# A change to a kernel

A Trainium2 kernel in raw Bass. Each change is traced through the code before it is run; then its result is given, and at the end why.

## The inputs

From the reference program:

~~~python
kernel_name = 'mk_decoder_postln_d1_seqx_r8_2ddfc9'
~~~

The reference program's inputs, by name, type and shape:

~~~text
x: float32 [16, 128, 256]
ctx_2048: float32 [16, 128, 256]
mask_Bx1xSxS_fk0: float32 [16, 1, 128, 128]
L0_attn_Wqkv: float32 [768, 256]
L0_attn_bqkv: float32 [768]
L0_attn_Wo: float32 [256, 256]
L0_attn_bo: float32 [256]
L0_xattn_Wq: float32 [256, 256]
L0_xattn_Wk: float32 [256, 256]
L0_xattn_Wv: float32 [256, 256]
L0_xattn_Wo: float32 [256, 256]
L0_xattn_gate: float32 [1, 32, 1, 1]
L0_ffn_wq: float32 [256, 2048]
L0_ffn_bq: float32 [2048]
L0_ffn_wk: float32 [256, 2048]
L0_ffn_bk: float32 [2048]
L0_ffn_wv: float32 [256, 2048]
L0_ffn_bv: float32 [2048]
L0_ffn_wo: float32 [2048, 256]
L0_ffn_bo: float32 [256]
L0_ffn_ln1_w: float32 [256]
L0_ffn_ln1_b: float32 [256]
L0_ffn_ln2_w: float32 [256]
L0_ffn_ln2_b: float32 [256]
L0_ffn_w_gate: float32 [256, 4]
L0_ffn_we1: float32 [4, 256, 256]
L0_ffn_be1: float32 [4, 256]
L0_ffn_we2: float32 [4, 256, 256]
L0_ffn_be2: float32 [4, 256]
~~~

## The kernel

This version passes the check below. Parts that the changes do not touch are left out, as marked.

~~~python
from contextlib import ExitStack
import numpy as np
import concourse.bass as bass
from concourse import mybir
F32 = mybir.dt.float32
F32R = mybir.dt.float32r
BF16 = mybir.dt.bfloat16
ALU = mybir.AluOpType
ACT = mybir.ActivationFunctionType
AX = mybir.AxisListType
EPS = 1e-5
VIA = {False: lambda t, i: False, True: lambda t, i: False}
FMAX = 3.4028234663852886e38
NB, S, D = 16, 128, 256
PAIRS_Q = [0, 0, 0, 1, 1, 2]
PAIRS_K = [0, 1, 2, 0, 1, 0]
class Lane:
    def __init__(self):
        self.todo, self.cur, self.rest = [], None, 0
    def busy(self):
        return self.cur is not None or len(self.todo) > 0
    def tick(self, force=False):
        self.rest -= 1
        if self.rest > 0 and not force:
            return
        while self.cur is not None or self.todo:
            if self.cur is None:
                self.cur = self.todo.pop(0)()
            r = next(self.cur, 0)
            if r:
                self.rest = r
                return
            self.cur = None
class Prog:
    def __init__(self, nc, ctx):
        self.nc, self.ctx = nc, ctx
        self.q = {e: [] for e in ("pe", "dve", "act", "pool", "sp")}
        self.sems, self.count, self.seen = {}, {}, {}
    def sem(self, name):
        if name not in self.sems:
            self.sems[name] = self.ctx.enter_context(self.nc.semaphore(name))
            self.count[name] = 0
        return self.sems[name]
    def wait(self, eng, toks):
        for t in toks:
            if t is None:
                continue
            name, v = t
            if self.seen.get((eng, name), 0) < v:
                self.seen[(eng, name)] = v
                s = self.sem(name)
                self.q[eng].append(lambda e, s=s, v=v: e.wait_ge(s, v))
    def op(self, eng, fn, waits=(), inc=None, by=1):
        self.wait(eng, waits)
        if inc is None:
            self.q[eng].append(fn)
            return None
        s = self.sem(inc)
        self.count[inc] += by
        self.q[eng].append(lambda e: fn(e).then_inc(s, by))
        return (inc, self.count[inc])
    def dma(self, out, in_, waits, inc, eng="sp"):
        return self.op(eng, lambda e: e.dma_start(out, in_), waits, inc, 16)
    def emit(self):
        with self.nc.Block() as block:
            def run(name):
                def body(e):
                    for f in self.q[name]:
                        f(e)
                return body
            block.sync(run("sp"))
            block.gpsimd(run("pool"))
            block.scalar(run("act"))
            block.vector(run("dve"))
            block.tensor(run("pe"))
def mm3(P, out, lh, ll, rh, rl, waits, start, stop, inc=None, skip=False):
    tok = None
    for n, (a, b) in enumerate(((lh, rh), (lh, rl), (ll, rh))):
        tok = P.op("pe", lambda e, a=a, b=b, n=n: e.matmul(
            out, a, b, start=start and n == 0, stop=stop and n == 2, skip_group_check=skip),
            waits if n == 0 else (), inc if n == 2 else None)
    return tok
def program(nc, I, out, phases=4, nchunks=8):
    ctx = ExitStack()
    P = Prog(nc, ctx)
    def sb(name, shape, dt=F32, st=ctx):
        return st.enter_context(nc.sbuf_tensor(name, shape, dt))
    bank = [ctx.enter_context(nc.psum_tensor(f"bank{k}", [128, 512], F32)) for k in range(8)]
    free = [() for _ in range(8)]
    X = sb("X", [128, NB, D])
# ... lines 91 to 97 left out
    ve = sb("ve", [128, 8])
    rstd = sb("rstd", [128, 8])
    loads = [P.dma(ident[:, :], I["c_ident"], (), "ld_c"),
             P.dma(causal[:, :], I["c_causal"], (), "ld_c"),
             P.dma(causalT[:, :], I["c_causalT"], (), "ld_c")]
    t_c = loads[-1]
    xv = I["x"].rearrange("b p d -> p b d")
    t_x = [P.dma(X[:, 2 * c:2 * c + 2, :], xv[:, 2 * c:2 * c + 2, :], (), f"ld_x{c}") for c in range(8)]
    t_idb = P.op("dve", lambda e: e.tensor_copy(identb[:, :], ident[:, :]), [t_c], "k_dve")
    t_half = P.op("dve", lambda e: e.memset(mhalf[:, :], -0.5), (), "k_dve")
    xdone = {b: (t_x[b // 2],) for b in range(NB)}
    ln_n = [0]
    ln_free = [() for _ in range(8)]
    z_free = [()]
    def layernorm(src, srcw, dst, dstw, name):
        k = ln_n[0] % 8
        ln_n[0] += 1
        t = P.op("dve", lambda e: e.bn_stats(stat[:, k, :], src), [*srcw, *ln_free[k]], "ln_dve")
        t = P.op("dve", lambda e: e.bn_aggr(mv[:, k, :], stat[:, k, :]), [t], "ln_dve")
        t = P.op("dve", lambda e: e.tensor_scalar(ve[:, k:k + 1], mv[:, k, 1:2], EPS, None, ALU.add), [t], "ln_dve")
        t = P.op("pool", lambda e: e.tensor_tensor(rstd[:, k:k + 1], ve[:, k:k + 1], mhalf[:, 0:1], ALU.pow),
                 [t, t_half], "ln_pool")
        def last():
            t2 = P.op("dve", lambda e: e.tensor_scalar(dst, src, mv[:, k, 0:1], rstd[:, k:k + 1],
                                                       ALU.subtract, ALU.mult), [t, *dstw], name)
            ln_free[k] = (t2,)
            return t2
        return last
    st_ab = ExitStack()
    STK = sb("stk", [128, 320, 128], BF16, st_ab)
    VPOOL = sb("vpool", [128, 256, 32], F32, st_ab)
    XTh_ = [sb(f"XTh{i}", [128, 2, 256], F32R, st_ab) for i in range(2)]
    XTl_ = [sb(f"XTl{i}", [128, 2, 256], F32R, st_ab) for i in range(2)]
    ab = sb("ab", [128, 2, 256], F32, st_ab)
    tt = sb("tt", [128, 4, 256], F32, st_ab)
    y = sb("y", [128, 2, 256], F32, st_ab)
    z = sb("z", [128, D], F32, st_ab)
    PB = [sb(f"PB{i}", [128, 3, 2, 256], BF16, st_ab) for i in range(2)]
    PT = [sb(f"PT{i}", [128, 512], F32, st_ab) for i in range(3)]
    R = sb("R", [128, 256], F32, st_ab)
    ON = sb("ON", [128, 256], F32, st_ab)
    OS = sb("OS", [128, 256], F32, st_ab)
    OTh = sb("OTh", [128, 256], F32R, st_ab)
    OTl = sb("OTl", [128, 256], F32R, st_ab)
    sc = {"ab": (), "pb": [(), ()], "npb": 0, "y": (), "tt": (), "bank7": False, "ab_held": False}
    xt_free = [(), ()]
    pt_free = [() for _ in range(3)]
    smallf = {"R": (), "ON": (), "OT": (), "XB": ()}
    ahead_lane, split_lane, end_lane, shift_lane, init_lane = Lane(), Lane(), Lane(), Lane(), Lane()
    lanes = (ahead_lane, split_lane, end_lane, shift_lane, init_lane)
    xnext = {}
    pv_done = {}
    B_STACK = [(i + 3) % 5 for i in range(5)]
    B_VP = [("s", 0, 160), ("a", 0, 192), ("s", 1, 224), ("a", 1, 128), ("s", 2, 96), ("a", 2, 0), ("s", 3, 32), ("a", 3, 64)]
    def drain(which):
        while any(l.busy() for l in which):
            for l in which:
                l.tick(True)
    def small_layer(L, nd, nh, adapter, st):
        nI = nh // 8
        w = 32 // nI
        half = nd // 2
        NQ = 32 if adapter else 16
        KR = 128 if adapter else 99
        KS_ = 128 if adapter else 96
        kinds = ("s", "a") if adapter else ("s",)
        U = (2 if adapter else 1) * 2 * nI
        UU = 2 * nI
        NBUF = 5 if adapter else 10
        NVP = 4 if adapter else 10
        CH = 2
        NCH = nchunks
        nkt = 3 if adapter else 2
        tens = ("q", "k", "a")[:nkt]
        def s_(n, shape, dt=F32):
            return sb(L + "_" + n, shape, dt, st)
        Wh = s_("Wh", [128, 2, 1024], F32R)
        Wl = s_("Wl", [128, 2, 1024], F32R)
        if adapter:
            tabs = s_("tabs", [128, 3, 128])
        else:
            tabs = VPOOL[:, 224:248, :].rearrange("p (t a) b -> p t (a b)", t=6)
        if adapter:
            QS = [STK[:, 64 * j:64 * j + 32, :] for j in B_STACK]
            KS = [STK[:, 64 * j + 32:64 * j + 48, :] for j in B_STACK]
            AS = [STK[:, 64 * j + 48:64 * j + 64, :] for j in B_STACK]
            VP = {k: [None] * NVP for k in kinds}
            for k, i, o in B_VP:
                VP[k][i] = VPOOL[:, o:o + 32, :]
            Wst = [VPOOL[:, 160 + 32 * n:192 + 32 * n, :].rearrange("p a b -> p (a b)") for n in range(2)]
        else:
            QS = [STK[:, 32 * i:32 * i + 16, :] for i in range(NBUF)]
            KS = [STK[:, 32 * i + 16:32 * i + 32, :] for i in range(NBUF)]
            VP = {"s": [VPOOL[:, 16 * i:16 * i + 16, :] for i in range(NVP)]}
            AS = None
# ... lines 193 to 200 left out
        if adapter:
            CX = s_("CX", [128, 2, 256])
            MK = [s_(f"MK{i}", [128, 2, 128]) for i in range(2)]
            MT = [s_(f"MT{i}", [128, 2, 128]) for i in range(2)]
# ... lines 205 to 209 left out
        RW = {k: 3 * nd + (6 if adapter and k == "q" else 0) for k in tens}
        DR = {k: [nc.dram_tensor(f"{L}dr{k}{i}", [2, RW[k] * nh * 128], BF16, kind="Internal").ap()
                  for i in range(2)] for k in tens}
        DS = [nc.dram_tensor(f"{L}ds{i}", [len(kinds), 3 * nh, 128], BF16, kind="Internal").ap() for i in range(2)]
# ... lines 214 to 223 left out
        def split_weights():
            for n in range(2):
                ns = slice(n * 1024, n * 1024 + 1024)
                twh = P.op("act", lambda e, n=n, ns=ns: e.activation(Whf[:, ns], Wst[n], ACT.Copy), [tw], "w_act")
                twl = P.op("dve", lambda e, n=n, ns=ns: e.tensor_tensor(Wlf[:, ns], Wst[n], Whf[:, ns].bitcast(F32), ALU.subtract),
                           [twh], "w_dve")
            wtok[:] = [twh, twl]
            if adapter:
                wtok.append(P.op("act", lambda e: e.activation(tg[:, :], gt[:, :], ACT.Tanh), [tw_g], "w_act"))
# ... lines 233 to 252 left out
        def from_a(bufs):
            out_ = []
            for p in bufs:
                last = [b for b in range(2 * nchunks) if b % 10 == p]
                if last:
                    if ("A", "s", last[-1]) not in pv_done:
                        return None
                    out_.append(pv_done[("A", "s", last[-1])])
            return out_ + [wtok_a[1]]
        def init_stack(i):
            p = 2 * B_STACK[i]
            while from_a((p, p + 1)) is None:
                yield 1
            fr = from_a((p, p + 1))
            ts = [P.op("pool", lambda e, T=T: e.memset(T, 0.0), fr, "z_pool") for T in (QS[i], KS[i], AS[i])]
            yield 1
            for T, r in ((KS, 48), (AS, 51)):
                for g in (0, 64):
                    t_ones[i] = P.dma(T[i][g + r:g + r + 3, :, :], ot[0:3, :], [ts[-1]], f"ld_o{i}")
            for k in tens:
                stack_free[(k, i)] = (ts[-1],)
        def init_vp(k, i, o):
            bufs = (o // 16, o // 16 + 1) if o < 160 else ()
            while from_a(bufs) is None or (o == 224 and ("A", 2 * nchunks - 1) not in xnext):
                yield 1
            more = (*a_last["bo"], *a_last["tabs"]) if o == 224 else ()
            vp_free[(k, i)] = (P.op("pool", lambda e: e.memset(VP[k][i], 0.0), [wtok[1], *more, *from_a(bufs)], "z_pool"),)
            yield 1
# ... lines 281 to 284 left out
        def dr_sem(k, i):
            if not adapter:
                return f"dr_{k}{i}"
            p = 2 * B_STACK[i]
            return {"q": f"dr_q{p}", "k": f"dr_k{p}", "a": f"dr_q{p + 1}"}[k]
        st_ready = {}
        cx_free = [()]
        mk_free = [() for _ in range(2)]
        mask_used = {}
        v_ready, m_ready, mt_ready, c_ready = {}, {}, {}, {}
        def load_small(c):
            i = c % 2
            c_ready[c] = P.dma(CX[:, :, :], I["ctx"].rearrange("b p d -> p b d")[:, 2 * c:2 * c + 2, :],
                               cx_free[0], "ld_cx")
        def load_mask(c):
            i = c % 2
            m_ready[c] = P.dma(MK[i][:, :, :], I["mask"].rearrange("b o p k -> p (b o) k")[:, 2 * c:2 * c + 2, :],
                               mk_free[i], f"ld_mk{i}")
        def pieces(c):
            out_ = []
            i2 = c % 2
            g = 6
            xt, xt_last, t_mk = {}, {}, {}
            def transpose_in(n):
                for b in range(2):
                    src = CX[:, b, :] if n else X[:, 2 * c + b, :]
                    sw = (c_ready[c],) if n else xdone[2 * c + b]
                    for t in range(2):
                        tk = P.op("pe", lambda e, t=t, src=src, b=b: e.transpose(
                            bank[g][:, t * 256 + b * 128:t * 256 + b * 128 + 128], src[:, t * 128:t * 128 + 128], ident[:, :]),
                            [*sw, *free[g], t_c], "xt_pe" if (b, t) == (1, 1) else None)
                if n:
                    cx_free[0] = (tk,)
                    if c + 1 < NCH:
                        load_small(c + 1)
                gh = XTh[n][:, :, :].rearrange("p a b -> p (a b)")
                gl = XTl[n][:, :, :].rearrange("p a b -> p (a b)")
                yield 1
                t1 = P.op("act", lambda e: e.activation(gh, bank[g][:, :], ACT.Copy), [tk, *xt_free[n]], "xt_act")
                yield 1
                t2 = P.op("dve", lambda e: e.tensor_tensor(gl, bank[g][:, :], gh.bitcast(F32), ALU.subtract),
                          [t1, *xt_free[n]], "xt_dve")
                free[g] = (t2,)
                xt[n] = (t1, t2)
                yield 1
            def masks():
                while c >= 2 and c - 2 not in mask_used:
                    yield 1
                for b in range(2):
                    tk = P.op("pe", lambda e, b=b: e.transpose(bank[g][:, b * 128:b * 128 + 128], MK[i2][:, b, :], ident[:, :]),
                              [t_mk[0], *free[g], t_c], "mt_pe" if b else None)
                yield 1
                t1 = P.op("act", lambda e: e.activation(MT[i2][:, :, :].rearrange("p a b -> p (a b)"), bank[g][:, 0:256], ACT.Copy),
                          [tk, *mask_used.get(c - 2, ())], "mt_act")
                free[g] = (t1,)
                mt_ready[c] = (t1, t_mk[0])
            def clamp():
                mkf = MK[i2][:, :, :].rearrange("p a b -> p (a b)")
                t_mk[0] = P.op("dve", lambda e: e.tensor_scalar(mkf, mkf, -FMAX, None, ALU.max), [m_ready[c]], "mk_dve")
                yield 1
            def project(ti):
                k = tens[ti]
                n = 1 if ti == 2 else 0
                col0 = 0 if ti == 0 else 256
                for hf in range(2):
                    for t in range(2):
                        cs = slice(col0 + hf * 128, col0 + hf * 128 + 128)
                        tk = mm3(P, bank[g][:, hf * 256:hf * 256 + 256], Wh[:, t, cs], Wl[:, t, cs],
                                 XTh[n][:, t, :], XTl[n][:, t, :], [*wtok, *xt[n], *free[g]],
                                 t == 0, t == 1, "pj_pe" if (hf, t) == (1, 1) else None)
                    yield 1
                while sc["ab_held"]:
                    yield 1
                sc["ab_held"] = True
                tev = []
                for hf in range(2):
                    if adapter:
                        f = lambda e, hf=hf: e.activation(ab[:, hf, :], bank[g][:, hf * 256:hf * 256 + 256], ACT.Copy,
                                                          scale=1.0 if ti else float(1.0 / np.sqrt(8.0)))
                    else:
                        f = lambda e, hf=hf: e.activation(ab[:, hf, :], bank[g][:, hf * 256:hf * 256 + 256], ACT.Identity,
                                                          bias=bcol[:, 2 * ti + hf:2 * ti + hf + 1])
                    tev.append(P.op("act", f, [tk, *sc["ab"]] + ([] if adapter else [tw_b]), "ab_act"))
                free[g] = (tev[-1],)
                split_lane.todo.append(lambda: split(ti, k, tev[1]))
                yield 2
            def split(ti, k, te):
                pb = sc["npb"] % 2
                sc["npb"] += 1
                if ti == 2:
                    src, e2 = ab, te
                else:
                    src = y
                    v3 = lambda a: a.rearrange("p (b s) -> p b s", b=2)
                    tc = 0 if ti == 0 or adapter else 3
                    v4 = lambda a: a.rearrange("p f (b s) -> p (f b) s", b=2)
                    cosb = tabs[:, tc, :].unsqueeze(1).to_broadcast([128, 4, 128])
                    for hf in range(2):
                        sinb = tabs[:, tc + 1 + hf, :].unsqueeze(1).to_broadcast([128, 2, 128])
                        p1 = P.op("pool", lambda e, hf=hf, sinb=sinb: e.tensor_tensor(
                            v3(tt[:, hf, :]), v3(ab[:, 1 - hf, :]), sinb, ALU.mult), [te, *sc["tt"], tw_t], "rp_pool")
                    d1 = P.op("dve", lambda e: e.tensor_tensor(v4(tt[:, 2:4, :]), v4(ab[:, :, :]), cosb, ALU.mult),
                              [te, *sc["tt"], tw_t], "rp_dve")
                    sc["ab"] = (p1, d1)
                    if not adapter:
                        a_last["tabs"] = (p1, d1)
                    sc["ab_held"] = False
                    e2 = P.op("pool", lambda e: e.tensor_tensor(y[:, :, :], tt[:, 2:4, :], tt[:, 0:2, :], ALU.add),
                              [d1, p1, *sc["y"]], "rp_pool")
                    sc["tt"] = (e2,)
                    yield 2
                h1 = P.op("act", lambda e: e.activation(PB[pb][:, 0, :, :], src[:, :, :], ACT.Copy),
                          [e2, *sc["pb"][pb]], "sp_act")
                h2 = P.op("pool", lambda e: e.tensor_tensor(y[:, :, :], src[:, :, :], PB[pb][:, 0, :, :], ALU.subtract),
                          [h1, *sc["y"]], "sp_pool")
                if ti == 2:
                    sc["ab"] = (h2,)
                    sc["ab_held"] = False
                yield 2
                h3 = P.op("act", lambda e: e.activation(PB[pb][:, 1, :, :], y[:, :, :], ACT.Copy), [h2], "sp_act")
                h4 = P.op("pool", lambda e: e.tensor_tensor(PB[pb][:, 2, :, :], y[:, :, :], PB[pb][:, 1, :, :], ALU.subtract),
                          [h3], "sp_pool")
                sc["y"] = (h4,)
                yield 1
                dr = DR[k][i2]
                wv = dr[:, 0:3 * nd * nh * 128].rearrange("b (a p t) -> b p a t", a=6, p=128)
                for b in range(2):
                    twr = P.dma(wv[b], PB[pb][:, :, :, b * 128:b * 128 + 128].rearrange("p a f t -> p (a f) t"),
                                [h4], f"dw_{k}{i2}")
                sc["pb"][pb] = (twr,)
                yield 2
                rows = dr.rearrange("b (r c) -> b r c", c=nh * 128)
                for b in range(2):
                    i3 = (2 * c + b) % NBUF
                    while (k, i3) not in stack_free:
                        yield 1
                    fr = stack_free.pop((k, i3))
                    T = {"q": QS, "k": KS, "a": AS}[k][i3]
# ... lines 423 to 436 left out
            def values(n, b):
                k = kinds[n]
                bi = (2 * c + b) % NVP
                while (k, bi) not in vp_free:
                    yield 1
                fr = vp_free.pop((k, bi))
                for t in range(2):
                    xs = slice(b * 128, b * 128 + 128)
                    tk = mm3(P, bank[g][:, 0:256], XTh[n][:, t, xs], XTl[n][:, t, xs], Wh[:, t, 512:768], Wl[:, t, 512:768],
                             [*xt[n], *wtok, *free[g]], t == 0, t == 1, "v_pe" if t else None)
                if b:
                    xt_free[n] = (tk,)
                yield 1
                vv = VP[k][bi][:, :, :].rearrange("p (g i) x -> p g i x", i=nI)
                src = bank[g][:, 0:256].rearrange("p (g i x) -> p g i x", i=nI, x=nd)
                for i in range(nI):
                    t1 = P.op("act", lambda e, i=i: e.activation(vv[:, :, i, w * i:w * i + w], src[:, :, i, :], ACT.Copy),
                              [tk, *fr], "v_act")
                free[g] = (t1,)
                v_ready[(k, 2 * c + b)] = t1
                yield 2
            if adapter:
                out_ += [lambda: transpose_in(1)]
            out_ += [lambda: transpose_in(0), lambda: project(0), lambda: project(1)]
            if adapter:
                out_ += [lambda: project(2), clamp, masks]
            for n in range(nkt - 1):
                for b in range(2):
                    out_.append(lambda n=n, b=b: values(n, b))
            return out_
        s_red, pv_last, shift_ready, o_done = {}, {}, {}, {}
        nmf = [(), ()]
        nmT_free = [(), ()]
        nmb_free = [()]
        def unit_of(u):
            b, r = divmod(u, U)
            kd, r = divmod(r, UU)
            t, i = divmod(r, nI)
            return b, kd, t, i, [(nh // 2) * t + nI * j + i for j in range(4)]
        def kst(kd):
            return (KS, AS)[kd] if adapter else KS
        def max_unit(u):
            b, kd, t, i, hs = unit_of(u)
            c, bb = divmod(b, 2)
            i3 = b % NBUF
            ts = slice(0, 128)
            kb = u % 2
            wt = [st_ready[("q", b)], st_ready[("a" if kd else "k", b)], t_ones[i3], *free[kb]]
            for j, h in enumerate(hs):
                tk = P.op("pe", lambda e, j=j, h=h: e.matmul(
                    bank[kb][:, j * 128:j * 128 + 128], QS[i3][0:KS_, h, ts], kst(kd)[i3][0:KS_, h % 16, ts],
                    start=True, stop=True), wt, "s_pe" if j == 3 else None)
            while nmf[b % 2] is None:
                shift_lane.tick(True)
            m = nm[b % 2]
            dst = m[:, kd, t, i, :]
            if kd == 0:
                mk = MK[c % 2][:, bb, :] if adapter else causal[:, :]
                mw = mt_ready[c] if adapter else (t_c,)
                for j in range(4):
                    sl = bank[kb][:, j * 128:j * 128 + 128]
                    tr = P.op("dve", lambda e, j=j, sl=sl: e.tensor_tensor_reduce(
                        out=sl, in0=sl, in1=mk, scale=-1.0, scalar=FMAX, op0=ALU.add, op1=ALU.min,
                        accum_out=dst[:, j:j + 1]), [tk, *mw, *nmf[b % 2]], "m_dve" if j == 3 else None)
            else:
                tr = P.op("dve", lambda e: e.tensor_reduce(dst, bank[kb][:, :].rearrange("p (a b) -> p a b", a=4),
                                                           AX.X, ALU.max, negate=True), [tk, *nmf[b % 2]], "m_dve")
            free[kb] = (tr,)
            if b % 2 == 1 and u % U == UU - 1:
                mk_free[c % 2] = (tr,)
            if u % U == U - 1:
                nmf[b % 2] = None
                shift_lane.todo.append(lambda: shift(b, tr))
        def shift(b, tr):
            c, bb = divmod(b, 2)
            i3 = b % NBUF
            nk = len(kinds)
            W_ = nk * nh
            src = nm[b % 2][:, :, :, :, :]
            t1 = None
            for kd in range(nk):
                for t in range(2):
                    o = t * (nh // 2)
                    t1 = P.op("dve", lambda e, kd=kd, t=t, o=o: e.tensor_copy(
                        nr[:, kd, o:o + nh // 2].rearrange("p (j i) -> p i j", j=4), src[:, kd, t, :, :]),
                        [tr, *nmb_free[0]], "sh_dve")
            nmf[b % 2] = (t1,)
            t2 = P.op("dve", lambda e: e.tensor_copy(nmb[:, :, 0, :], nr[:, :, :]), [t1, *nmb_free[0]], "sh_dve")
            t3 = P.op("dve", lambda e: e.tensor_tensor(nb[:, :, :], nr[:, :, :], nmb[:, :, 0, :], ALU.subtract), [t2], "sh_dve")
            t4 = P.op("dve", lambda e: e.tensor_copy(nmb[:, :, 1, :], nb[:, :, :]), [t3], "sh_dve")
            t5 = P.op("dve", lambda e: e.tensor_tensor(nmb[:, :, 2, :], nb[:, :, :], nmb[:, :, 1, :], ALU.subtract), [t4], "sh_dve")
            yield 2
            while sc["bank7"]:
                yield 1
            sc["bank7"] = True
            g = 7
            gv = bank[g][:, :].bitcast(BF16)
            for kd in range(nk):
                tk = P.op("pe", lambda e, kd=kd: e.transpose(gv[0:3 * nh, kd * 128:kd * 128 + 128],
                                                             nmb[:, kd, :, :].rearrange("p a b -> p (a b)"), identb[:, :]),
                          [t5, t_idb, *free[g]], "sh_pe" if kd == nk - 1 else None)
            nmb_free[0] = (tk,)
            yield 1
            nT = nmT[b % 2]
            ta = P.op("act", lambda e: e.activation(nT[:, :, :].rearrange("p a b -> p (a b)"), gv[0:3 * nh, 0:nk * 128], ACT.Copy),
                      [tk, *nmT_free[b % 2]], "sh_act")
            free[g] = (ta,)
            sc["bank7"] = False
            ds = DS[b % 2]
            td = P.dma(ds.rearrange("k p t -> p k t"), nT[:, :, :], [ta], f"ds{L}{b % 2}")
            nmT_free[b % 2] = (td,)
            yield 1
            dv = ds.rearrange("k (p h) t -> (k p) h t", p=3)
            for hg in range(2 if adapter else 1):
                row = 64 * hg + 48 if adapter else 96
                td = P.dma(QS[i3][row:row + 3 * nk, 16 * hg:16 * hg + 16, :], dv[:, 16 * hg:16 * hg + 16, :], [td],
                           f"dsh{L}{b % 2}")
            shift_ready[b] = td
        def via_pool(t, i):
            return VIA[adapter](t, i)
        def main_unit(u):
            b, kd, t, i, hs = unit_of(u)
            c, bb = divmod(b, 2)
            i3 = b % NBUF
            ts = slice(0, 128)
            kb = 2 + u % 2
            for j, h in enumerate(hs):
                tk = P.op("pe", lambda e, j=j, h=h: e.matmul(
                    bank[kb][:, j * 128:j * 128 + 128], kst(kd)[i3][0:KR, h % 16, ts], QS[i3][0:KR, h, ts],
                    start=True, stop=True), [shift_ready[b], t_ones[i3], *free[kb]], "t_pe" if j == 3 else None)
            pi = u % 3
            if kd == 0:
                mk = (MT[c % 2][:, bb, :] if adapter else causalT[:, :]).unsqueeze(1).to_broadcast([128, 4, 128])
                v4 = lambda a: a.rearrange("p (a b) -> p a b", a=4)
                mw = mt_ready[c] if adapter else (t_c,)
                if via_pool(t, i):
                    tm = P.op("act", lambda e: e.activation(PT[pi][:, :], bank[kb][:, :], ACT.Copy), [tk, *pt_free[pi]], "mt_act")
                    free[kb] = (tm,)
                    tm = P.op("pool", lambda e: e.tensor_tensor(v4(PT[pi][:, :]), v4(PT[pi][:, :]), mk, ALU.add),
                              [tm, *mw], "mt_pool")
                    return pi, tm
                tm = P.op("dve", lambda e: e.tensor_tensor(v4(PT[pi][:, :]), v4(bank[kb][:, :]), mk, ALU.add),
                          [tk, *pt_free[pi], *mw], "mt_dve")
                free[kb] = (tm,)
                te = P.op("act", lambda e: e.activation(PT[pi][:, :], PT[pi][:, :], ACT.Exp), [tm], "e_act")
            else:
                te = P.op("act", lambda e: e.activation(PT[pi][:, :], bank[kb][:, :], ACT.Exp), [tk, *pt_free[pi]], "e_act")
                free[kb] = (te,)
            return te
        def late_exp(pi, tm):
            return P.op("act", lambda e: e.activation(PT[pi][:, :], PT[pi][:, :], ACT.Exp), [tm], "e_act")
        def pv_unit(u, te):
            b, kd, t, i, hs = unit_of(u)
            ob = 4 + (b * len(kinds) + kd) % 2
            k = kinds[kd]
            bi = b % NVP
            first = (t, i) == (0, 0)
            last = (t, i) == (1, nI - 1)
            wt = [te, v_ready[(k, b)], t_one, *free[ob]]
            pi = u % 3
            for den in range(2):
                for j, h in enumerate(hs):
                    lw = ones[:, i, :] if den else VP[k][bi][:, h, :]
                    cs = den * 256 + t * 128
                    tk = P.op("pe", lambda e, j=j, lw=lw, cs=cs, den=den: e.matmul(
                        bank[ob][32 * j:32 * j + 32, cs:cs + 128], lw, PT[pi][:, j * 128:j * 128 + 128],
                        start=first and den == 0, stop=last and den == 1, skip_group_check=True),
                        wt, "pv_pe" if (den, j) == (1, 3) else None)
            pt_free[pi] = (tk,)
# ... lines 606 to 615 left out
        def normalise(b, kd, ob, tk):
# ... lines 617 to 620 left out
                          [tk, *smallf["R"]], "n_dve")
                yield 1
            if adapter and kd:
                for t in range(2):
                    sl = slice(t * 128, t * 128 + 128)
                    t2 = P.op("dve", lambda e, t=t, sl=sl: e.scalar_tensor_tensor(
                        out=ON[:, sl], in0=bank[ob][:, sl], scalar=tg[:, t:t + 1], in1=R[:, sl],
                        op0=ALU.mult, op1=ALU.mult), [t1, wtok[2], *smallf["ON"]], "n_dve")
            else:
                t2 = P.op("dve", lambda e: e.tensor_tensor(dst[:, :], bank[ob][:, 0:256], R[:, :], ALU.mult),
                          [t1, *smallf["ON"], *smallf["XB"]], "n_dve")
            free[ob] = (t2,)
            smallf["R"] = (t2,)
            if adapter and kd == 0:
                yield 1
                return
            if adapter:
                t2 = P.op("pool", lambda e: e.tensor_tensor(ON[:, :], ON[:, :], OS[:, :], ALU.add), [t2], "n_pool")
                yield 1
                t3 = P.op("act", lambda e: e.activation(OTh[:, :], ON[:, :], ACT.Copy), [t2, *smallf["OT"]], "n_act")
                t4 = P.op("pool", lambda e: e.tensor_tensor(OTl[:, :], ON[:, :], OTh[:, :].bitcast(F32), ALU.subtract),
                          [t3, *smallf["OT"]], "n_pool")
            else:
                for t in range(2):
                    sl = slice(t * 128, t * 128 + 128)
                    t3 = P.op("act", lambda e, t=t, sl=sl: e.activation(OTh[:, sl], ON[:, sl], ACT.Identity,
                                                                        bias=bcol[:, 4 + t:5 + t]),
                              [t2, *smallf["OT"]], "n_act")
                for t in range(2):
                    sl = slice(t * 128, t * 128 + 128)
                    t4 = P.op("dve", lambda e, t=t, sl=sl: e.scalar_tensor_tensor(
                        out=OTl[:, sl], in0=ON[:, sl], scalar=bcol[:, 4 + t:5 + t], in1=OTh[:, sl].bitcast(F32),
                        op0=ALU.add, op1=ALU.subtract), [t3, *smallf["OT"]], "n_dve")
            smallf["ON"] = (t3, t4)
            if adapter:
                resid = X[:, b, :]
                rw = xdone[b]
            else:
                resid = OS[:, :]
                rw = (P.op("pool", lambda e: e.tensor_tensor(OS[:, :], X[:, b, :], bo, ALU.add),
                           [*xdone[b], tw_bo, *smallf["XB"]], "xb_pool"),)
                a_last["bo"] = rw
            yield 5 if adapter else 5
            toks = (t3, t4)
            while sc["bank7"]:
                yield 1
            sc["bank7"] = True
            g = 7
            for t in range(2):
                sl = slice(t * 128, t * 128 + 128)
                tk = mm3(P, bank[g][:, 0:256], OTh[:, sl], OTl[:, sl], Wh[:, t, 768:1024], Wl[:, t, 768:1024],
                         [*toks, *free[g]], t == 0, t == 1, "wo_pe" if t else None)
            smallf["OT"] = (tk,)
            yield 1
            tz_ = P.op("dve", lambda e: e.tensor_tensor(z[:, :], bank[g][:, 0:256], resid, ALU.add),
                       [tk, *rw, *z_free[0]], "z_dve")
            free[g] = (tz_,)
            sc["bank7"] = False
            smallf["XB"] = (tz_,)
            fin = layernorm(z[:, :], (tz_,), X[:, b, :], (), "ln_dve")
            yield 1
            tx = fin()
            z_free[0] = (tx,)
            xdone[b] = (tx,)
            xnext[(L, b)] = True
            if adapter:
                saved[b] = P.dma(x2d[b], X[:, b, :], [tx], f"sv{b // 4}")
        NU = NCH * 2 * U
        LAG = U + (12 if adapter else 8)
        ahead = 1 if adapter else 2
        if adapter:
            load_small(0)
            for c in range(min(2, NCH)):
                load_mask(c)
        else:
            for c in range(min(ahead, NCH)):
                ahead_lane.todo += pieces(c)
            drain(lanes)
        delay = 6 if adapter else 0
        pend = {}
        def force():
            for l in lanes:
                l.tick(True)
        def step(s):
            r = s % (2 * U)
            if s < NU and r == delay and s // (2 * U) + ahead < NCH:
                ahead_lane.todo += pieces(s // (2 * U) + ahead)
            if s < NU:
                b, kd = s // U, s % U // UU
                while ("q", b) not in st_ready or ("ak"[kd == 0], b) not in st_ready or (adapter and b // 2 not in mt_ready):
                    force()
                max_unit(s)
            shift_lane.tick()
            end_lane.tick()
            ahead_lane.tick()
            split_lane.tick()
            v = s - LAG
            if 0 <= v < NU:
                while v // U not in shift_ready:
                    shift_lane.tick(True)
                    end_lane.tick(True)
                pend[v] = main_unit(v)
            if isinstance(pend.get(v - 1, ("",))[0], int):
                pend[v - 1] = late_exp(*pend[v - 1])
            end_lane.tick()
            ahead_lane.tick()
            split_lane.tick()
            if 0 <= v - 2 < NU:
                b, kd = (v - 2) // U, (v - 2) % U // UU
                while (kinds[kd], b) not in v_ready or free[4 + (b * len(kinds) + kd) % 2] is None:
                    force()
                pv_unit(v - 2, pend.pop(v - 2))
            shift_lane.tick()
# ... lines 734 to 739 left out
            if adapter and s < NU:
                if r == 0 and 2 <= c < NCH:
                    load_mask(c)
        return dict(step=step, n=NU, steps=NU + LAG + 3, pieces=pieces, split_weights=split_weights, wtok=wtok,
                    init=init_q if adapter else None)
    x2d = nc.dram_tensor("x2", [NB, 128, 256], F32, kind="Internal").ap()
    saved = {}
    layer_free, wtok_a, a_last = [], [], {}
    LA = small_layer("A", 16, 16, False, st_ab)
    wtok_a.extend(LA["wtok"])
    LB = small_layer("B", 8, 32, True, st_ab) if phases >= 2 else None
# ... lines 751 to 792 left out
    def norm(b):
        fins[b] = layernorm(src[:, c * n + b, :], xdone[c * n + b], XN[:, b, :], xn_free[b], "xn_dve")
    def norm2(b):
        tn[b] = fins[b]()
# ... lines 797 to 820 left out
def big_attention(P, nc, I, st, st2, sb, bank, free, X, xdone, ident, causal, t_c, layernorm, layer_free, x2d, saved, nb):
    L = "C"
    enter = tuple(layer_free)
    def s_(n, shape, dt=F32):
        return sb(L + "_" + n, shape, dt, st)
    def k_(n, shape, dt=F32):
        return sb(L + "_" + n, shape, dt, st2)
    W = 2048
    Wh = [k_(f"Wh{i}", [128, W], F32R) for i in range(2)]
    Wl = [k_(f"Wl{i}", [128, W], F32R) for i in range(2)]
    XN = k_("XN", [128, 4, 256])
    XF = k_("XF", [128, 2, 512])
# ... lines 833 to 843 left out
    QK = [s_(f"QK{i}", [128, 2, 512]) for i in range(3)]
    V = [s_(f"V{i}", [128, 4, 256]) for i in range(2)]
    Pt = [s_(f"P{i}", [128, 512]) for i in range(2)]
    PT = s_("PT", [128, 512])
# ... lines 848 to 861 left out
    def load_half(src, n, dst, sem, waits):
        return P.dma(dst, src[:, n * 1024:n * 1024 + 1024], waits, sem)
    def split_half(i, n, src, waits):
        ns = slice(n * 1024, n * 1024 + 1024)
        a = P.op("act", lambda e: e.activation(Wh[i][:, ns], src, ACT.Copy), waits, "w_act")
        b = P.op("dve", lambda e: e.tensor_tensor(Wl[i][:, ns], src, Wh[i][:, ns].bitcast(F32), ALU.subtract), [a], "w_dve")
        wt.setdefault(i, ())
        wt[i] += (a, b)
        return b
    gs = [0]
    def gb():
        gs[0] ^= 1
        g = 6 + gs[0]
        def fr(t=None):
            if t is None:
                return free[g]
            free[g] = (t,)
        return g, fr
# ... lines 880 to 892 left out
    def prepare(c):
        return normed_transposed(P, L, c, 4, X, xdone, wcol, t_w, XN, xn_free, XF, XTh[0], XTl[0],
                                 lambda: (*xt_free[0], *xf_free[0]), bank, gb, ident, t_c, layernorm)
# ... lines 896 to 937 left out
    def scores(u):
        qi, kb, qk = u % 2, u % 2, u % 3
        for b in range(4):
            bs = slice(b * 128, b * 128 + 128)
            tk = P.op("pe", lambda e, bs=bs: e.matmul(bank[kb][:, bs], QK[qk][:, 0, bs], QK[qk][:, 1, bs],
                                                      start=True, stop=True),
                      [ready[(u, 0)], ready[(u, 1)], *free[kb]], "s_pe" if b == 3 else None)
        qk_free[qk] = (tk,)
        for b in range(4):
            sl = bank[kb][:, b * 128:b * 128 + 128]
            tr = P.op("dve", lambda e, b=b, sl=sl: e.tensor_tensor_reduce(
                out=sl, in0=sl, in1=causal[:, :], scale=-1.0, scalar=FMAX, op0=ALU.add, op1=ALU.min,
                accum_out=nm[qi][:, b:b + 1]), [tk, *nmf[qi]], "m_dve" if b == 3 else None)
        return tr
    def exps(u, tr):
        qi = kb = u % 2
        for b in range(4):
            bs = slice(b * 128, b * 128 + 128)
            te = P.op("act", lambda e, b=b, bs=bs: e.activation(Pt[qi][:, bs], bank[kb][:, bs], ACT.Exp, scale=-1.0,
                                                                bias=nm[qi][:, b:b + 1], accum_out=sm[qi][:, b:b + 1]),
                      [tr, *p_free[qi], *smf[qi]], "e_act" if b == 3 else None)
        free[kb] = (te,)
        nmf[qi] = (te,)
        return te
    def soft(u, te):
        qi = u % 2
        td = P.op("dve", lambda e: e.reciprocal(rc[qi][:, :], sm[qi][:, :]), [te, *smf[qi]], "r_dve")
        tp = P.op("pool", lambda e: e.tensor_tensor(
            Pt[qi][:, :].rearrange("p (a b) -> p a b", a=4), Pt[qi][:, :].rearrange("p (a b) -> p a b", a=4),
            rc[qi][:, :].unsqueeze(2).to_broadcast([128, 4, 128]), ALU.mult), [td], "r_pool")
        smf[qi] = (tp,)
        return tp
    def turn(u, tp):
        qi = u % 2
        for b in range(4):
            bs = slice(b * 128, b * 128 + 128)
            tk = P.op("pe", lambda e, bs=bs: e.transpose(bank[2][:, bs], Pt[qi][:, bs], ident[:, :]),
                      [tp, t_c, *free[2]], "t_pe" if b == 3 else None)
        p_free[qi] = (tk,)
        ta = P.op("act", lambda e: e.activation(PT[:, :], bank[2][:, :], ACT.Copy), [tk, *pt_free[0]], "pt_act")
        free[2] = (ta,)
        return ta
    def pv(u, c, ta):
        hp, hh = divmod(u % 16, 2)
        h = 2 * hp + hh
        for b in range(4):
            bs = slice(b * 128, b * 128 + 128)
            tk = P.op("pe", lambda e, b=b, bs=bs: e.matmul(bank[3][:, bs], V[hp % 2][:, b, hh * 128:hh * 128 + 128],
                                                           PT[:, bs], start=True, stop=True),
                      [ta, ready[("v", c, hp, 0)], ready[("v", c, hp, 1)], *free[3]], "pv_pe" if b == 3 else None)
        pt_free[0] = (tk,)
# ... lines 989 to 997 left out
    def outp(u, toks):
        hp, hh = divmod(u % 16, 2)
        cs = slice(1536 + hh * 256, 1536 + hh * 256 + 256)
        for b in range(4):
            yb = 4 + b // 2
            bs = slice(b * 128, b * 128 + 128)
            for n, (x_, w_) in enumerate(((OTh, Wh), (OTh, Wl), (OTl, Wh))):
                tk = P.op("pe", lambda e, b=b, n=n, x_=x_, w_=w_, yb=yb, bs=bs: e.matmul(
                    bank[yb][:, (b % 2) * 256:(b % 2) * 256 + 256], x_[:, bs], w_[hp][:, cs],
                    start=(u % 16 == 0 and b % 2 == 0 and n == 0), stop=(u % 16 == 15 and b % 2 == 1 and n == 2),
                    skip_group_check=True), [*toks, *wt[hp], *free[yb]], "y_pe" if (b, n) == (3, 2) else None)
        ot_free[0] = (tk,)
        return tk
    def residual(c, tk):
        for b in range(4):
            yb = 4 + b // 2
            bi = 4 * c + b
            t1 = P.op("dve", lambda e, b=b, yb=yb, bi=bi: e.tensor_tensor(
                X[:, bi, :], bank[yb][:, (b % 2) * 256:(b % 2) * 256 + 256], X[:, bi, :], ALU.add),
                [tk, *xdone[bi], saved[bi]], "x_dve")
            free[yb] = (t1,)
            t2 = P.op("pool", lambda e, bi=bi: e.tensor_tensor(X[:, bi, :], X[:, bi, :], bo[:, :], ALU.add),
                      [t1, t_bo], "x_pool")
            xdone[bi] = (t2,)
# ... lines 1022 to 1031 left out
    NU = 16 * nch
    te, tp, ta, to, w_last = {}, {}, {}, {}, {}
# ... lines 1034 to 1042 left out
    for u in range(NU + 3):
# ... lines 1044 to 1074 left out
        if c + 1 < nch:
# ... lines 1076 to 1079 left out
            if r == 13:
                xt_free[0] = (tlast,)
                while steps:
                    steps.pop(0)()
        elif c + 1 == nch:
# ... lines 1085 to 1102 left out
            if r == 13:
                xt_free[0] = (tlast,)
                while dsteps:
                    dsteps.pop(0)()
    layer_free.clear()
    layer_free.extend([tk, *xdone[nb - 1], *[t for k in range(8) for t in free[k]]])
    return dict(Wh=Wh[:2], Wl=Wl[:2], XN=XN, XF=XF, XTh=XTh[0], XTl=XTl[0], wcol=wcol2, t_w=t_w2, xt=dxt, wt=(*wt[0], *wt[1]))
def experts(P, nc, I, st, sb, bank, free, X, xdone, ident, causal, t_c, layernorm, layer_free, x2d, saved, nb, ov, kept):
    L = "D"
    enter = tuple(layer_free)
    def s_(n, shape, dt=F32):
        return sb(L + "_" + n, shape, dt, st)
# ... lines 1115 to 1119 left out
    XN = kept["XN"]
    XF = [kept["XF"], s_("XF1", [128, 2, 512])]
    XTh = [kept["XTh"], s_("XTh1", [128, 2, 512], F32R)]
    XTl = [kept["XTl"], s_("XTl1", [128, 2, 512], F32R)]
    G = [s_(f"G{i}", [128, 512]) for i in range(2)]
    HH = [s_(f"HH{i}", [128, 8, 512], F32R) for i in range(2)]
    HL = [s_(f"HL{i}", [128, 8, 512], F32R) for i in range(2)]
# ... lines 1127 to 1147 left out
    def gb():
        gs[0] = (gs[0] + 1) % 4
        g = 4 + gs[0]
        def fr(t=None):
            if t is None:
                return free[g]
            free[g] = (t,)
        return g, fr
# ... lines 1156 to 1164 left out
    def load_x2(c):
        x2t[c] = P.dma(X2[c % 2][:, :, :], x2d[4 * c:4 * c + 4].rearrange("b p d -> p b d"),
                       [*[saved[4 * c + b] for b in range(4)], *x2_free[c % 2]], f"ld_x2{c % 2}")
    def prepare(c):
        return normed_transposed(P, L, c, 4, X, xdone, wcol, t_w, XN, xn_free, XF[c % 2], XTh[c % 2], XTl[c % 2],
                                 lambda: xt_free[c % 2], bank, gb, ident, t_c, layernorm)
    def gate(c, xt):
# ... lines 1172 to 1178 left out
        D_ = lambda fn, w: P.op("dve", fn, w, "g_dve")
# ... lines 1180 to 1210 left out
        e_, it = divmod(m, 2)
# ... lines 1212 to 1224 left out
    def combine(c, b, hd, tcomb):
# ... lines 1226 to 1229 left out
        for e_ in range(4):
            kb = e_
            for it in range(2):
                m = e_ * 2 + it
                cs = slice(m * 256, m * 256 + 256)
                tk = mm3(P, bank[kb][:, 0:256], HH[i][:, m, bs], HL[i][:, m, bs], W2h[:, cs], W2l[:, cs],
                         [*hd[m], *wt, *free[kb]], it == 0, it == 1, "o_pe" if it else None)
            t1 = P.op("dve", lambda e, e_=e_, kb=kb: e.tensor_tensor(tb[e_ % 2][:, :], bank[kb][:, 0:256], b2[:, e_, :], ALU.add),
                      [tk, t_b2, *yf[yi]] + ([] if e_ < 2 else [tprev[e_ % 2]]), "o_dve")
            free[kb] = (t1,)
            in1 = X2[i][:, b, :] if e_ == 0 else y[yi][:, :]
            t2 = P.op("dve", lambda e, e_=e_, in1=in1: e.scalar_tensor_tensor(
# ... lines 1242 to 1247 left out
        def last():
            t = fin()
            yf[yi] = (t,)
            P.dma(ov[:, bi, :], X[:, bi, :], [t], "st_o")
# ... lines 1252 to 1288 left out
def tables():
# ... lines 1290 to 1295 left out
    def tab(theta, pos, nh, scale):
        ang = (pos[None, :] * theta[:, None]).astype(f)
        ang = np.repeat(ang, nh, axis=0)
        co, si = np.cos(ang), np.sin(ang)
        sc = f(scale)
        return np.stack([co * sc, -si * sc, si * sc, co, -si, si], axis=1).astype(f)
    bf = mybir.dt.np(BF16)
    c["c_zero"] = np.zeros((6, 4096), bf)
# ... lines 1304 to 1311 left out
    si[64:] *= -1
    sc = f(1.0 / np.sqrt(128.0))
    c["Ctabs"] = np.stack([co * sc, si * sc, co, si], axis=1).astype(f)
    return c
def rows_ktile(w):
    return np.ascontiguousarray(w.reshape(2, 128, -1).transpose(1, 0, 2).reshape(128, -1))
def halves(nd, nh):
    return np.array([h * nd + f * (nd // 2) + d for f in range(2) for d in range(nd // 2) for h in range(nh)])
def layouts(a):
    f = {}
    pA, pB = halves(16, 16), halves(8, 32)
    W = np.asarray(a["L0_attn_Wqkv"]).T
# ... lines 1324 to 1354 left out
def kernel(**inputs):
    import concourse.bacc as bacc
    from concourse.bass_utils import run_bass_kernel_spmd as run
    nc = bacc.Bacc("TRN2", target_bir_lowering=False, num_devices=1)
    arrays = {**tables(), **layouts(inputs)}
    I = {k: nc.dram_tensor("in_" + k, v.shape, mybir.dt.from_np(v.dtype), kind="ExternalInput").ap()
         for k, v in arrays.items()}
    out = nc.dram_tensor("out_0", (NB, S, D), F32, kind="ExternalOutput").ap()
    program(nc, I, out)
    r = run(nc, [{"in_" + k: v for k, v in arrays.items()}], core_ids=[0])
    return r.results[0]["out_0"]
~~~

## The check

Each version is built for the chip and then run in the instruction-level simulator with its race detector on. The run must end, and the outputs must be finite and agree with the reference within bounds. A version can fail by a data race, a semaphore race, a deadlock, NaN or inf, wrong values, a read of memory that it has not written, or a refusal by the build. The simulator fills memory that was never written with NaN and refuses most reads of bytes that still belong to an earlier tile.

## Change 1, to the kernel above

~~~diff
--- before.py
+++ after.py
@@ -9,6 +9,7 @@
 ACT = mybir.ActivationFunctionType
 AX = mybir.AxisListType
 EPS = 1e-5
+M1, M2 = 2, 2
 VIA = {False: lambda t, i: False, True: lambda t, i: False}
 FMAX = 3.4028234663852886e38
 NB, S, D = 16, 128, 256
@@ -139,7 +140,7 @@
     OS = sb("OS", [128, 256], F32, st_ab)
     OTh = sb("OTh", [128, 256], F32R, st_ab)
     OTl = sb("OTl", [128, 256], F32R, st_ab)
-    sc = {"ab": (), "pb": [(), ()], "npb": 0, "y": (), "tt": (), "bank7": False, "ab_held": False}
+    sc = {"ab": (), "pb": [(), ()], "npb": 0, "y": (), "tt": (), "max_bank": 1, "ab_held": False}
     xt_free = [(), ()]
     pt_free = [() for _ in range(3)]
     smallf = {"R": (), "ON": (), "OT": (), "XB": ()}
@@ -326,7 +327,7 @@
                           [t1, *xt_free[n]], "xt_dve")
                 free[g] = (t2,)
                 xt[n] = (t1, t2)
-                yield 1
+                yield M2
             def masks():
                 while c >= 2 and c - 2 not in mask_used:
                     yield 1
@@ -338,6 +339,7 @@
                           [tk, *mask_used.get(c - 2, ())], "mt_act")
                 free[g] = (t1,)
                 mt_ready[c] = (t1, t_mk[0])
+                yield M1
             def clamp():
                 mkf = MK[i2][:, :, :].rearrange("p a b -> p (a b)")
                 t_mk[0] = P.op("dve", lambda e: e.tensor_scalar(mkf, mkf, -FMAX, None, ALU.max), [m_ready[c]], "mk_dve")
@@ -481,6 +483,7 @@
             i3 = b % NBUF
             ts = slice(0, 128)
             kb = u % 2
+            sc["max_bank"] = kb
             wt = [st_ready[("q", b)], st_ready[("a" if kd else "k", b)], t_ones[i3], *free[kb]]
             for j, h in enumerate(hs):
                 tk = P.op("pe", lambda e, j=j, h=h: e.matmul(
@@ -526,22 +529,17 @@
             t4 = P.op("dve", lambda e: e.tensor_copy(nmb[:, :, 1, :], nb[:, :, :]), [t3], "sh_dve")
             t5 = P.op("dve", lambda e: e.tensor_tensor(nmb[:, :, 2, :], nb[:, :, :], nmb[:, :, 1, :], ALU.subtract), [t4], "sh_dve")
             yield 2
-            while sc["bank7"]:
-                yield 1
-            sc["bank7"] = True
-            g = 7
+            g = sc["max_bank"] ^ 1
             gv = bank[g][:, :].bitcast(BF16)
             for kd in range(nk):
                 tk = P.op("pe", lambda e, kd=kd: e.transpose(gv[0:3 * nh, kd * 128:kd * 128 + 128],
                                                              nmb[:, kd, :, :].rearrange("p a b -> p (a b)"), identb[:, :]),
                           [t5, t_idb, *free[g]], "sh_pe" if kd == nk - 1 else None)
             nmb_free[0] = (tk,)
-            yield 1
             nT = nmT[b % 2]
             ta = P.op("act", lambda e: e.activation(nT[:, :, :].rearrange("p a b -> p (a b)"), gv[0:3 * nh, 0:nk * 128], ACT.Copy),
                       [tk, *nmT_free[b % 2]], "sh_act")
             free[g] = (ta,)
-            sc["bank7"] = False
             ds = DS[b % 2]
             td = P.dma(ds.rearrange("k p t -> p k t"), nT[:, :, :], [ta], f"ds{L}{b % 2}")
             nmT_free[b % 2] = (td,)
@@ -662,9 +660,6 @@
                 a_last["bo"] = rw
             yield 5 if adapter else 5
             toks = (t3, t4)
-            while sc["bank7"]:
-                yield 1
-            sc["bank7"] = True
             g = 7
             for t in range(2):
                 sl = slice(t * 128, t * 128 + 128)
@@ -675,7 +670,6 @@
             tz_ = P.op("dve", lambda e: e.tensor_tensor(z[:, :], bank[g][:, 0:256], resid, ALU.add),
                        [tk, *rw, *z_free[0]], "z_dve")
             free[g] = (tz_,)
-            sc["bank7"] = False
             smallf["XB"] = (tz_,)
             fin = layernorm(z[:, :], (tz_,), X[:, b, :], (), "ln_dve")
             yield 1
@@ -686,7 +680,7 @@
             if adapter:
                 saved[b] = P.dma(x2d[b], X[:, b, :], [tx], f"sv{b // 4}")
         NU = NCH * 2 * U
-        LAG = U + (12 if adapter else 8)
+        LAG = U + (8 if adapter else 8)
         ahead = 1 if adapter else 2
         if adapter:
             load_small(0)
~~~

### Trace

1. The hunks in order.
 - `M1, M2 = 2, 2`: new constants.
 - `sc`: key `"bank7"` goes and `"max_bank": 1` comes.
 - `transpose_in`: the last yield becomes `yield M2`. `masks`: `yield M1` is added after `mt_ready[c]`.
 - `max_unit`: `sc["max_bank"] = kb` before the score matmuls (banks 0 and 1).
 - `shift`: bank 7 becomes `sc["max_bank"] ^ 1`. The bank7 wait loop goes, and so does the `yield 1` between the transposes and the copy to `nmT`.
 - `normalise`: the bank7 hold goes; it stays on bank 7.
 - `LAG` of layer B: U + 12 becomes U + 8.

2. Yields. `Lane.tick` sets `rest = r` and returns, so 2 instead of 1 delays the next piece by one unforced tick. `masks` sets `mt_ready` before its new yield, so nothing waits for a token that comes later. `tick(True)` ignores `rest`, so the force loops still advance.

3. Bank 7 without the flag: can two writers meet? The printed users of the flag were `shift` and `normalise`. `shift` has left the bank. `normalise` yields between `wo_pe` and `free[g] = (tz_,)`, but a Lane runs one generator until it ends. The line that queues `normalise` is left out; if it is `end_lane`, as the lane's name suggests, no second one enters. An unseen reader of `sc["bank7"]` cannot be excluded, and no printed line is one.

4. Banks 0 and 1 in `shift`: is `free[g]` current at that moment? `max_unit` has emitted matmuls and not yet set `free[kb]` only while it runs `while nmf[b % 2] is None: shift_lane.tick(True)`. There `max_bank` is kb, so `shift` takes kb ^ 1. For u=16 in B, kb=0 and g=1; `free[1]` is `tr` of u=15. Outside that window, after u=15, g=0 and `free[0]` is `tr` of u=14. `shift` then sets `free[g] = (ta,)`, and the next score unit of that bank waits for it through `*free[kb]`. There is no yield between transposes and `free[g]`, so no other generator sees a stale value. PE, DVE and ACT accesses to the bank are chained.

5. Size and flags in that bank. For B the output is 96 partitions by 256 bf16, 512 bytes of a 2 KiB bank. The Trainium skill's PSUM page says a 2-byte transpose overwrites and clears the bank's bits; the following score matmuls all have `start=True`, so no sum is lost.

6. What else did the removed `yield 1` in `shift` order? The DRAM scratch `DS[b % 2]` is written by `td = P.dma(ds..., nT, [ta], ...)` and read by the `dsh` DMA into `QS`. The write for batch b waits for `ta` only. The earlier read, of batch b-2, is known to be finished where someone waits for `shift_ready[b-2]`; the printed waiter is `main_unit`. So the question is whether `ta` of b comes after such a wait.

7. Layer A, by hand. nI = 2, U = 4, LAG = 12, two `shift_lane` ticks per ordinary step (a third, forced, only in the loops).
 - s=3: `max_unit(3)` queues shift(0). s=4 and later: its transposes, `td`, `dsh` for `DS[0]`.
 - s=11: `max_unit(11)` queues shift(2). First tick: DVE copies, `yield 2`, rest = 2. Last tick of the step: rest = 1, returns.
 - s=12: first tick, rest = 0, so shift(2) goes on. This is before `main_unit(0)`, since v = 12 - 12 = 0 is handled after the ticks.
 
 Before the change this tick emitted the transposes and stopped at `yield 1`. `main_unit(0)` then emitted its score matmuls with wait `shift_ready[0]`, its DVE add, and its `ACT.Exp` waiting for `tm`. Only at the step's last tick came `ta`. ACT is strict FIFO, so `ta` stood behind an Exp that depended on `dsh` of batch 0, and the DS write of batch 2 was ordered.
 
 After the change the same tick emits transposes, `ta` and `td` together, all ahead of `main_unit(0)`. PE, ACT and SP have not waited for `dsh` of batch 0.

8. Does another wait close it? `ta` waits for `tk` and `nmT_free[0]`; the latter is the first DMA of batch 0 (`ds`), not `dsh`. `tk` waits for `t5` (DVE copies behind `max_unit(11)`), `t_idb` and `free[g]` (a `tr`). Score units read `QS` rows 0 to 95, with waits `st_ready` and `t_ones`, not the shift rows. Stack reloads come ten batches later. Both DMAs are on the SP queue, but the Trainium skill's DMA page says the order available to an author is the completion semaphore, and that nothing orders DMAs across the 16 engines. It does say that within one queue of one engine a later descriptor's completion implies the earlier one finished reading; the two transfers have different shapes (`DS` from 48 rows, then `QS` rows 96 to 98), so the same bytes need not lie on the same engine. None of these waits is for batch 0's `dsh`.

9. Middle and last trips. shift(b) is queued at s = 4b+3 and writes DS at the first tick of s = 4b+4, where v = 4(b-2) has not yet been emitted: b=8 at s=36 against `main_unit(24)`, b=15 at s=64 against `main_unit(52)`. It recurs from b=2 on. The `dsh` semaphore has the same gap: `dsh` of b can be issued while the wait for b-2 is outstanding. The write of `DS` precedes that increment.

10. Layer B with the shorter LAG. U = 16, LAG = 24. shift(b) is queued at 16b+15 and `main_unit(16(b-2))` is emitted at 16b-8, well before. `step` forces the shift lane before `main_unit` until `shift_ready` exists; `shift` now has no loop of its own. DS is ordered here.

11. Weighing. Banks, yields and B's LAG hold on the printed lines. The fault expected first is in layer A: likely batch 2's DMA write of `DS[0]` has no order after batch 0's `dsh` read, since the copy and DMA moved ahead of the Exp that carried the wait. The semaphore gap comes second. In time the read is likely long finished, so values should be right; the doubt is whether two DMAs of one SP queue count as ordered. Forecast: a data race on DRAM.

Verdict before the run: it fails with a data race (chance of passing: 36 in 100).

### Result

The version failed with a semaphore race.

~~~text
SemaphoreRace: SP (I-171) increments semaphore 156:dshA0 from 16 to 32 and is not ordered after PE (I-10972)'s wait for it >= 16, which can be met by SP (I-143) (incremented it to 16) and also by this update: on hardware the wait may pass after either.
~~~

## Trying a fix

Step 9 already found the semaphore gap: `dshA0` rises from 16 to 32 at SP I-171, batch 2's `dsh`, unordered after PE I-10972's wait for batch 0's I-143. The DMAs of `shift` need that batch's `t_pe` token; it exists only once `main_unit` is emitted.

~~~diff
--- before.py
+++ after.py
@@ -468,4 +468,5 @@
             return out_
         s_red, pv_last, shift_ready, o_done = {}, {}, {}, {}
+        shift_used = {}
         nmf = [(), ()]
         nmT_free = [(), ()]
@@ -530,4 +531,6 @@
             t5 = P.op("dve", lambda e: e.tensor_tensor(nmb[:, :, 2, :], nb[:, :, :], nmb[:, :, 1, :], ALU.subtract), [t4], "sh_dve")
             yield 2
+            while b >= 2 and b - 2 not in shift_used:
+                yield 1
             g = sc["max_bank"] ^ 1
             gv = bank[g][:, :].bitcast(BF16)
@@ -542,5 +545,5 @@
             free[g] = (ta,)
             ds = DS[b % 2]
-            td = P.dma(ds.rearrange("k p t -> p k t"), nT[:, :, :], [ta], f"ds{L}{b % 2}")
+            td = P.dma(ds.rearrange("k p t -> p k t"), nT[:, :, :], [ta, shift_used.get(b - 2)], f"ds{L}{b % 2}")
             nmT_free[b % 2] = (td,)
             yield 1
@@ -563,4 +566,5 @@
                     bank[kb][:, j * 128:j * 128 + 128], kst(kd)[i3][0:KR, h % 16, ts], QS[i3][0:KR, h, ts],
                     start=True, stop=True), [shift_ready[b], t_ones[i3], *free[kb]], "t_pe" if j == 3 else None)
+            shift_used.setdefault(b, tk)
             pi = u % 3
             if kd == 0:
~~~

SP now waits for a matmul of batch b-2 that follows PE's wait, before both the `DS` write and the `dsh` increment. In layer A `shift(2)` moves to the last tick of s=12, still on bank 1 and without a yield before `free[g]`. In layer B the entry exists already. The added loop could spin forever if a left-out line drains `shift_lane` too early, and bank 7 or the shorter LAG may hide a second fault; both seem less likely than a pass. Chance of passing: 82 in 100.

The patched version passed the check.

The run confirms that no race is left in the simulator, with layer B at `LAG` U + 8; the patched version was not run on a chip.

The patch cures the fault but adds more order than needed. "The DMAs of `shift` need that batch's `t_pe` token" is false: a wait of `td` for the existing `shift_ready[b - 2]` would also order the increment, after the increments that PE's wait counts (not run). The `while` loop gives up the early transposes and copy in layer A.

## Why change 1 failed

The deciding rule concerns a wait for at least a count: an increment that it did not count is safe when ordered after the wait, or after the increments that the wait counted. In layer A the removed `yield 1` supplied the first order, through the Exp ahead of `ta` on ACT. SP itself waited for neither.

For a chip (not run), the Trainium skill's DMA page says two in-flight DMAs sharing a semaphore can meet a wait with the first's data not landed, which would give stale `QS` rows 96 to 98 here only if both `dsh` transfers were in flight at once.

The trace in hindsight. Step 7 traced the right cause, but step 11 ranked the wrong consequence first: "batch 2's DMA write of `DS[0]` has no order after batch 0's `dsh` read". Step 9 had the reported fault, "The `dsh` semaphore has the same gap", yet gave it two sentences and set it behind `DS`, because the write comes earlier. That ranking needed the checker to flag two DMAs of one SP queue, which step 11 itself doubted. For the semaphore, the name `f"dsh{L}{b % 2}"` and two increments of 16 follow from the printed lines.

The failing run reported the semaphore and not batch 2's `DS` write, which SP issues before I-171. The patched version orders the `DS` write as well, since SP waits before `td`.

Steps 2, 5, 7 and 10 hold on the printed lines; step 3 rests on the left-out line that queues `normalise`. One example in step 4 is misplaced: u=16 in B belongs to batch 1, whose `nmf[1]` is still `()`, so the forcing loop does not run there; bank 1 is what `shift(0)` takes at the ordinary tick after `max_unit(16)`.

To carry over. When a yield is removed, instructions move ahead of other work in their queues: list the waits that this work carried for them and for the DMAs behind them. For each semaphore that those DMAs share with earlier batches, check that the next increment still follows the earlier wait, or the increments which that wait counted.
